# Separable convolution with batch norm, then a ring-ordered recurrent tanh scan

A Trainium2 kernel in raw Bass, and a series of changes to it. Each change is traced through the code, then its result is given.

The first phase walks ticks over 112 image rows: TensorE transposes `x`, ScalarE applies the ReLU and the centre tap, VectorE adds the other eight depthwise taps, and TensorE forms the pointwise output and the hidden pre-activation. GpSimd scatters these two into `s_x` and `s_pre`, in the order in which the second phase visits pixels. The second phase walks 897 tiles of `SEQ`: SP loads `pre_t` and `x_t`, TensorE adds the neighbour term in one of six PSUM banks, ScalarE takes the tanh, VectorE dots it with `w2_row` and `finish` writes `o_t`, which GpSimd scatters to `out`. Per part and level, VectorE forms neighbour sums in `neighbours`, TensorE transposes them in `turn`, and the result goes to `s_rows` for the tiles of the next level. Counting semaphores, all written by hand, order the engines and guard the ring slots.

## The inputs

The reference program's inputs, by name, type and shape:

~~~text
x: float32 [32, 56, 56, 256]
L0_conv_dw_kernel: float32 [3, 3, 1, 256]
L0_conv_dw_bias: float32 [256]
L0_conv_pw_kernel: float32 [1, 1, 256, 256]
L0_conv_pw_bias: float32 [256]
L0_conv_gamma: float32 [256]
L0_conv_beta: float32 [256]
L0_conv_moving_mean: float32 [256]
L0_conv_moving_var: float32 [256]
L1_conv_w1: float32 [512, 512]
L1_conv_b1: float32 [512]
L1_conv_w2: float32 [512]
L1_conv_b2: float32 []
L1_conv_w_y: float32 [256]
~~~

## The kernel

This version passes the check below.

~~~python
import numpy as np
from contextlib import ExitStack
import concourse.bass as bass
from concourse import mybir
B, H, W, C = 32, 56, 56, 256
HID = 512
P = 128
CK = C // P
EPS = 1e-3
NB = 16
HALVES = B // NB
WI = P // NB
T = W // WI
COLS = W * NB
PADX = 2
RROW = (W + 2 * PADX) * NB
DROW = (W + 2) * NB
NROW = (W + 1) * NB
ROWS = HALVES * H
PAIRS = ROWS // 2
HPAIRS = H // 2
R_SLOTS, D_SLOTS, X_SLOTS, U_SLOTS, N_SLOTS = 6, 6, 2, 3, 2
XO_SLOTS, EO_SLOTS = 4, 4
PART_TILES = (4, 3)
CONV_AT = 0
ROW_AT = 21
HID_LAG = 6
FIRST_TICK = -20
TILES1 = ROWS * T
LAST_TICK = TILES1 - 1 + ROW_AT + HID_LAG + 3
CONV_TAPS = [(0, 0), (0, 1), (0, 2), (1, 0), (1, 2), (2, 0), (2, 1), (2, 2)]
RINGS = H // 2
Q = P // B
GROUPS = RINGS // Q
LEVELS = 8 * RINGS
STAGE_LEVELS = LEVELS // GROUPS
TILES = 1 + sum(STAGE_LEVELS * (GROUPS - s) for s in range(GROUPS))
WRAP_LEVEL = 6
PAD = 7
WIN = 7
HIST = PAD + LEVELS + 1
OUT_OF_RANGE = B * H * W
PRE_SLOTS, XT_SLOTS, OUT_SLOTS, BANKS, AHEAD = 6, 8, 4, 6, 4
X_BEHIND = 4
V_ROWS = 4
def ring_point(r, i):
    if i < 0 or i >= max(1, 8 * r):
        return None
    if r == 0:
        return H // 2, W // 2
    e, k = divmod(i, 2 * r)
    y, x = ((-r, -r + k), (-r + k, r), (r, r - k), (r - k, -r))[e]
    y, x = y + H // 2, x + W // 2
    return (y, x) if 0 <= y < H and 0 <= x < W else None
def live(level):
    return GROUPS - level // STAGE_LEVELS
def ring_of(g, q):
    return RINGS - Q + 1 - Q * g + q
def tile_sequence():
    seq = [(0, GROUPS)]
    for level in range(LEVELS):
        seq += [(level, g) for g in range(live(level) - 1, -1, -1)]
    return seq
SEQ = tile_sequence()
TILE_AT = {at: c for c, at in enumerate(SEQ)}
def held(c):
    level, g = SEQ[c]
    qs = [q for q in range(Q) if ring_of(g, q) >= 0 and ring_point(ring_of(g, q), level) is not None]
    assert qs and qs == list(range(qs[0], qs[-1] + 1))
    return qs[0], qs[-1] + 1
def groups_of(part, level):
    n = live(level)
    return (n // 2, n) if part == 0 else (0, n // 2)
def part_of(level, g):
    return 0 if g >= live(level) // 2 else 1
def coef_layout():
    at_in, at_own, o_in, o_own = {}, {}, 0, 0
    for level in range(LEVELS - 1):
        for part in range(2):
            g0, g1 = groups_of(part, level + 1)
            if g1 > g0:
                at_in[part, level], at_own[part, level] = o_in, o_own
                o_in += (g1 - g0 + 1) * WIN
                o_own += g1 - g0
    return at_in, at_own, o_in, o_own
AT_IN, AT_OWN, N_IN, N_OWN = coef_layout()
def wrap_of(level):
    r = (level + 2) // 8
    assert 8 * r == level + 2
    q = (r - 1) % Q
    g = (RINGS - Q + 1 + q - r) // Q
    assert ring_of(g, q) == r and g == live(level) - 1 and live(level + 1) == live(level)
    return g, q
def shape_tables():
    where = {ring_point(r, i): (r, i) for r in range(RINGS + 1) for i in range(max(1, 8 * r))
             if ring_point(r, i) is not None}
    assert len(where) == H * W
    img = np.arange(B)
    at_group = {ring_of(g, q): (g, q) for g in range(GROUPS + 1) for q in range(Q)}
    store_row = np.full((P, TILES), OUT_OF_RANGE, np.int32)
    for c, (level, g) in enumerate(SEQ):
        for q in range(*held(c)):
            y, x = ring_point(ring_of(g, q), level)
            store_row[B * q:B * (q + 1), c] = (img * H + y) * W + x
    wave_row = np.zeros((P, TILES1), np.int32)
    for h in range(HALVES):
        for y in range(H):
            for w in range(W):
                r, i = where[y, w]
                g, q = at_group[r]
                t, wl = divmod(w, WI)
                b16 = np.arange(NB)
                wave_row[wl * NB + b16, (h * H + y) * T + t] = TILE_AT[i, g] * P + q * B + 2 * b16 + h
    assert len(np.unique(wave_row)) == wave_row.size
    coef_in = np.zeros((P, N_IN), np.float32)
    coef_own = np.zeros((P, N_OWN), np.float32)
    wrap = np.zeros((P, 2, LEVELS // 8), np.float32)
    for level in range(LEVELS - 1):
        t = level + 1
        for r in range(1, RINGS + 1):
            if ring_point(r, t) is None:
                continue
            g, q = at_group[r]
            part = part_of(t, g)
            g0 = groups_of(part, t)[0]
            y, x = ring_point(r, t)
            near = [where[p] for p in ((y - 1, x), (y + 1, x), (y, x - 1), (y, x + 1)) if p in where]
            for r2, i2 in [p for p in near if p < (r, t)]:
                g2, q2 = at_group[r2]
                rows = slice(B * q2, B * (q2 + 1))
                if t == 8 * r - 1 and i2 == 0:
                    assert level % 8 == WRAP_LEVEL and wrap_of(level) == (g, q)
                    wrap[rows, 0 if r2 == r else 1, level // 8] = 1.0 / len(near)
                    continue
                d = t - i2
                if r2 == r:
                    assert d == 1
                    coef_own[rows, AT_OWN[part, level] + g - g0] = 1.0 / len(near)
                else:
                    assert r2 == r - 1 and 1 <= d <= WIN and g2 - g == (q == 0)
                    coef_in[rows, AT_IN[part, level] + (g2 - g0) * WIN + WIN - d] = 1.0 / len(near)
    part_i = np.arange(P)
    sel = np.zeros((P, V_ROWS + 2), np.float32)
    for i in range(V_ROWS):
        sel[:, i] = ((part_i < 3 * B) & (part_i % B == i)) | (part_i == 3 * B) | (part_i == 3 * B + 1)
    sel[:, V_ROWS] = part_i == 3 * B
    sel[:, V_ROWS + 1] = part_i == 3 * B + 1
    shift = np.zeros((P, 2, P), np.float32)
    shift[part_i[:P - B], 0, part_i[:P - B] + B] = 1.0
    shift[part_i[P - B:], 1, part_i[P - B:] - (P - B)] = 1.0
    return store_row, wave_row, coef_in, coef_own, wrap, sel, shift
TABLES = ("store_row", "wave_row", "coef_in", "coef_own", "wrap", "sel", "shift")
def pair_ops(k):
    return CK * len([ky for ky, kx in CONV_TAPS if 0 <= k % HPAIRS + ky - 1 < HPAIRS])
CONV_BEFORE = [sum(pair_ops(m) for m in range(k)) for k in range(PAIRS + 1)]
def conv_done_for(k_last):
    return CONV_BEFORE[k_last + 1]
def top_taps_done(k):
    return CONV_BEFORE[k] + (3 * CK if k % HPAIRS else 0)
def relu_needed(k, ky):
    return 2 * CK * (k + ky)
def row_at_tick(tick):
    R, n = divmod(tick - ROW_AT, T)
    return (R, n) if 0 <= R < ROWS else (None, n)
def build(nc, x, dwk, dwb, pwk, pwb, gamma, beta, mmean, mvar, w1, b1, w2, b2, wy,
          store_row, wave_row, coef_in, coef_own, wrap, sel, shift, s_pre, s_x, out):
    f32, f32r = mybir.dt.float32, mybir.dt.float32r
    bf16, i32 = mybir.dt.bfloat16, mybir.dt.int32
    ALU = mybir.AluOpType
    ACT = mybir.ActivationFunctionType
    AX = mybir.AxisListType
    ctx = ExitStack()
    with ctx:
        def sb(name, shape, dt=f32):
            return ctx.enter_context(nc.sbuf_tensor(name, shape, dt))
        def sem(name):
            return ctx.enter_context(nc.semaphore(name))
        relu_rows = sb("relu_rows", [P, R_SLOTS, CK, RROW])
        dw_rows = sb("dw_rows", [P, D_SLOTS, CK, DROW])
        near = sb("near", [P, N_SLOTS, CK, NROW])
        u_hi = sb("u_hi", [P, U_SLOTS, 2 * CK, HID], f32r)
        u_lo = sb("u_lo", [P, U_SLOTS, 2 * CK, HID], f32r)
        x_tok = sb("x_tok", [P, X_SLOTS, T * C])
        w_hi = sb("w_hi", [P, 2 * CK, HID], f32r)
        w_lo = sb("w_lo", [P, 2 * CK, HID], f32r)
        pw = sb("pw", [P, CK, C])
        ident = sb("ident", [P, P])
        xo = sb("xo", [P, XO_SLOTS, C])
        eo = sb("eo", [P, EO_SLOTS, HID])
        wave_idx = sb("wave_idx", [P, TILES1], i32)
        taps = sb("taps", [P, CK, 9])
        dwb_c = sb("dwb_c", [P, CK])
        bias_rows = sb("bias_rows", [P, C], bf16)
        pick = sb("pick", [P, P], bf16)
        v_rows = sb("v_rows", [P, HID])
        sel_sb = sb("sel_sb", [P, V_ROWS + 2])
        b2_col = sb("b2_col", [P, 1])
        psum = ctx.enter_context(nc.psum_tensor("psum", [P, 8, 512], f32))
        x_ps = psum[:, 0:2 * CK, :].rearrange("p (c a) n -> p c (a n)", c=CK)
        class Region:
            def __init__(self, flat, size):
                self.flat, self.size, self.at = flat, size, 0
            def take(self, size):
                a = self.flat[:, self.at:self.at + size]
                self.at += size
                assert self.at <= self.size
                return a
        in_relu = Region(relu_rows[:, :, :, :].rearrange("p a b c -> p (a b c)"), R_SLOTS * CK * RROW)
        coef_in_sb = in_relu.take(N_IN)
        coef_own_sb = in_relu.take(N_OWN)
        wrap_sb = in_relu.take(2 * (LEVELS // 8)).rearrange("p (k n) -> p k n", k=2)
        in_near = Region(near[:, :, :, :].rearrange("p a b c -> p (a b c)"), N_SLOTS * CK * NROW)
        hist = in_near.take((GROUPS + 1) * HIST).rearrange("p (g n) -> p g n", g=GROUPS + 1)
        shift_sb = in_near.take(2 * P).rearrange("p (k n) -> p k n", k=2)
        win = [in_near.take((GROUPS + 1) * WIN).rearrange("p (g n) -> p g n", n=WIN) for _ in range(2)]
        own = [in_near.take(3 * B) for _ in range(2)]
        inner = [in_near.take(3 * B + 1) for _ in range(2)]
        in_dw = Region(dw_rows[:, :, :, :].rearrange("p a b c -> p (a b c)"), D_SLOTS * CK * DROW)
        pre_t = in_dw.take(PRE_SLOTS * HID).rearrange("p (k n) -> p k n", k=PRE_SLOTS)
        x_t = in_dw.take(XT_SLOTS * C).rearrange("p (k n) -> p k n", k=XT_SLOTS)
        o_t = in_dw.take(OUT_SLOTS * C).rearrange("p (k n) -> p k n", k=OUT_SLOTS)
        store_idx = in_dw.take(TILES).bitcast(i32)
        w2_row = in_dw.take(HID)
        wy_row = in_dw.take(C)
        in_uhi = Region(u_hi[:, :, :, :].rearrange("p a b c -> p (a b c)"), U_SLOTS * 2 * CK * HID)
        v_sel = in_uhi.take(V_ROWS * HID).rearrange("p (k n) -> p k n", k=V_ROWS)
        s_rows = in_uhi.take(2 * P).rearrange("p (k n) -> p k n", k=2)
        su = Region(relu_rows[:, :, :, :].rearrange("p a b c -> p (a b c)"), R_SLOTS * CK * RROW)
        gam, bet, mme, mva, pwb_r, inv, cst, t0, t1 = (su.take(C) for _ in range(9))
        w1a = su.take(CK * HID).rearrange("p (k n) -> p k n", k=CK)
        w1b = su.take(CK * HID).rearrange("p (k n) -> p k n", k=CK)
        pw_t = su.take(CK * C).rearrange("p (k n) -> p k n", k=CK)
        cst_b = su.take(CK * P).rearrange("p (k n) -> p k n", k=CK)
        wy_b = su.take(CK * P).rearrange("p (k n) -> p k n", k=CK)
        wy_s = su.take(C)
        b1_r = su.take(HID)
        brow, brow2 = su.take(C), su.take(C)
        be = su.take(HID)
        tmp_r = u_hi[:, 0, 0:2, :]
        x_in = [sem(f"x_in{i}") for i in range(X_SLOTS)]
        wts_in = sem("wts_in")
        setup_pe, setup_v, setup_a, setup_p = sem("setup_pe"), sem("setup_v"), sem("setup_a"), sem("setup_p")
        x_transposed = sem("x_transposed")
        row_ready = sem("row_ready")
        centre_ready = sem("centre_ready")
        conv_step = sem("conv_step")
        near_step = sem("near_step")
        hi_ready = sem("hi_ready")
        lo_ready = sem("lo_ready")
        xp_ready = sem("xp_ready")
        xp_copied = sem("xp_copied")
        hid_ready = sem("hid_ready")
        hid_copied = sem("hid_copied")
        x_stored = [sem(f"x_stored{i}") for i in range(XO_SLOTS)]
        e_stored = [sem(f"e_stored{i}") for i in range(EO_SLOTS)]
        tabs_in = sem("tabs_in")
        rows_in = sem("rows_in")
        cleared = sem("cleared")
        pre_clear = sem("pre_clear")
        v_ready = sem("v_ready")
        pre_in = [sem(f"pre_in{i}") for i in range(PRE_SLOTS)]
        xt_in = [sem(f"xt_in{i}") for i in range(XT_SLOTS)]
        passed = sem("passed")
        pre_ready = sem("pre_ready")
        th_ready = sem("th_ready")
        y_ready = sem("y_ready")
        win_ready = sem("win_ready")
        in_ready = sem("in_ready")
        own_ready = sem("own_ready")
        s_turned = sem("s_turned")
        hi_row = sem("hi_row")
        s_ready = sem("s_ready")
        out_ready = sem("out_ready")
        tile_out = [sem(f"tile_out{i}") for i in range(OUT_SLOTS)]
        x_v = x.rearrange("b h (w t) c -> h b w (t c)", t=T)
        out_rows = out.rearrange("b h w c -> (b h w) c")
        def pair_rows(ring, k, c, col):
            return ring[:, 2 * (k % 3):2 * (k % 3) + 2, c, col:col + COLS]
        def near_slot(h, y):
            return near[:, (h * (H + 1) + y + 1) % N_SLOTS, :, :]
        def near_sum(R):
            return near_slot(R // H, R % H - 1)[:, :, NB:NB + COLS]
        def part_cols(part):
            a = sum(PART_TILES[:part]) * P
            return a, PART_TILES[part] * P
        block = ctx.enter_context(nc.Block())
        @block.sync
        def _(sp):
            bc = lambda a, n: a.partition_broadcast(P)
            loads = [
                (gam, bc(gamma, C)), (bet, bc(beta, C)), (mme, bc(mmean, C)), (mva, bc(mvar, C)),
                (pwb_r, bc(pwb, C)), (wy_s, bc(wy, C)), (b1_r, bc(b1, HID)), (b2_col[:, :], bc(b2, 1)),
                (pw[:, :, :], pwk.rearrange("a b (k p) n -> p (a b k) n", p=P)),
                (w1a, w1[0:C, :].rearrange("(k p) n -> p k n", p=P)),
                (w1b, w1[C:2 * C, :].rearrange("(k p) n -> p k n", p=P)),
                (wave_idx[:, :], wave_row), (sel_sb[:, :], sel),
            ]
            for dst, src in loads:
                sp.dma_start(dst, src).then_inc(wts_in, 16)
            for k in range(CK):
                sp.dma_start(taps[:, k, :], dwk.rearrange("a b o (k p) -> k p (a b o)", p=P)[k],
                             allow_slow_non_contiguous=True).then_inc(wts_in, 16)
            sp.dma_start(dwb_c[:, :], dwb.rearrange("(k p) -> p k", p=P),
                         allow_slow_non_contiguous=True).then_inc(wts_in, 16)
            for R in range(ROWS):
                if R >= X_SLOTS:
                    sp.wait_ge(x_transposed, CK * (R - X_SLOTS + 1))
                sp.dma_start(x_tok[:, R % X_SLOTS, :],
                             x_v[R % H, R // H:B:HALVES, :, :]).then_inc(x_in[R % X_SLOTS], 16)
            sp.wait_ge(conv_step, CONV_BEFORE[PAIRS])
            sp.dma_start(coef_in_sb, coef_in).then_inc(tabs_in, 16)
            sp.dma_start(coef_own_sb, coef_own).then_inc(tabs_in, 16)
            sp.dma_start(wrap_sb, wrap).then_inc(tabs_in, 16)
            sp.wait_ge(lo_ready, 4 * ROWS)
            sp.dma_start(shift_sb, shift).then_inc(tabs_in, 16)
            sp.wait_ge(xp_ready, TILES1)
            sp.dma_start(store_idx, store_row).then_inc(rows_in, 16)
            sp.dma_start(w2_row, w2.partition_broadcast(P)).then_inc(rows_in, 16)
            sp.dma_start(wy_row, wy.partition_broadcast(P)).then_inc(rows_in, 16)
            for i in range(XO_SLOTS):
                sp.wait_ge(x_stored[i], 16 * (TILES1 // XO_SLOTS))
            for i in range(EO_SLOTS):
                sp.wait_ge(e_stored[i], 16 * (TILES1 // EO_SLOTS))
            sp.wait_ge(pre_clear, 1)
            for n in range(TILES + X_BEHIND):
                c = n
                if c < TILES:
                    q0, q1 = held(c)
                    if c >= PRE_SLOTS:
                        sp.wait_ge(passed, c - PRE_SLOTS + 1)
                    sp.dma_start(pre_t[B * q0:B * q1, c % PRE_SLOTS, :],
                                 s_pre[c * P + B * q0:c * P + B * q1, :]).then_inc(pre_in[c % PRE_SLOTS], 16)
                c = n - X_BEHIND
                if c >= 0:
                    q0, q1 = held(c)
                    if c >= XT_SLOTS:
                        sp.wait_ge(out_ready, c - XT_SLOTS + 1)
                    sp.dma_start(x_t[B * q0:B * q1, c % XT_SLOTS, :],
                                 s_x[c * P + B * q0:c * P + B * q1, :]).then_inc(xt_in[c % XT_SLOTS], 16)
        @block.gpsimd
        def _(pool):
            pool.memset(ident[:, :], 0.0).then_inc(setup_p, 1)
            pool.memset(pick[:, :], 0.0)
            pool.memset(bias_rows[:, :], 0.0)
            pool.memset(dw_rows[:, :, :, :], 0.0).then_inc(setup_p, 1)
            pool.wait_ge(setup_p, 2)
            pool.affine_select(out=ident[:, :], in_=ident[:, :], compare_op=ALU.not_equal, fill=1.0,
                               base=0, pattern=[[-1, P]], channel_multiplier=1).then_inc(setup_p, 1)
            pool.wait_ge(setup_v, SETUP_V)
            pool.memset(relu_rows[:, :, :, :], 0.0).then_inc(setup_p, 1)
            for tick in range(FIRST_TICK, LAST_TICK + 1):
                n = tick - ROW_AT - 2
                if 0 <= n < TILES1:
                    pool.wait_ge(xp_copied, n + 1)
                    pool.indirect_dma_start(s_x, bass.IndirectOffsetOnAxis(wave_idx[:, n:n + 1], 0),
                                            xo[:, n % XO_SLOTS, :], None, bounds_check=TILES * P - 1,
                                            oob_is_err=False).then_inc(x_stored[n % XO_SLOTS], 16)
                n = tick - ROW_AT - HID_LAG - 2
                if 0 <= n < TILES1:
                    pool.wait_ge(hid_copied, n + 1)
                    pool.indirect_dma_start(s_pre, bass.IndirectOffsetOnAxis(wave_idx[:, n:n + 1], 0),
                                            eo[:, n % EO_SLOTS, :], None, bounds_check=TILES * P - 1,
                                            oob_is_err=False).then_inc(e_stored[n % EO_SLOTS], 16)
            pool.wait_ge(lo_ready, 4 * ROWS)
            pool.memset(hist, 0.0)
            for part in range(2):
                pool.memset(own[part], 0.0)
                last = pool.memset(inner[part], 0.0)
            last.then_inc(cleared, 1)
            pool.wait_ge(rows_in, 48)
            for c in range(TILES):
                pool.wait_ge(out_ready, c + 1)
                pool.indirect_dma_start(out_rows, bass.IndirectOffsetOnAxis(store_idx[:, c:c + 1], 0),
                                        o_t[:, c % OUT_SLOTS, :], None, bounds_check=OUT_OF_RANGE - 1,
                                        oob_is_err=False).then_inc(tile_out[c % OUT_SLOTS], 16)
            for i in range(OUT_SLOTS):
                pool.wait_ge(tile_out[i], 16 * len(range(i, TILES, OUT_SLOTS)))
        @block.scalar
        def _(act):
            act.wait_ge(setup_v, 1)
            act.activation(t1, t0, ACT.Sqrt).then_inc(setup_a, 1)
            act.wait_ge(setup_p, 4)
            for tick in range(FIRST_TICK, LAST_TICK + 1):
                n = tick - ROW_AT - HID_LAG - 1
                if 0 <= n < TILES1:
                    act.wait_ge(hid_ready, n + 1)
                    if n >= EO_SLOTS:
                        act.wait_ge(e_stored[n % EO_SLOTS], 16 * (n // EO_SLOTS))
                    act.activation(eo[:, n % EO_SLOTS, :], psum[:, 4 + n % 2, :], ACT.Copy).then_inc(hid_copied, 1)
                n = tick - ROW_AT - 1
                if 0 <= n < TILES1:
                    act.wait_ge(xp_ready, n + 1)
                    if n >= XO_SLOTS:
                        act.wait_ge(x_stored[n % XO_SLOTS], 16 * (n // XO_SLOTS))
                    act.activation(xo[:, n % XO_SLOTS, :], psum[:, 6 + n % 2, 0:C], ACT.Copy).then_inc(xp_copied, 1)
                R, n = row_at_tick(tick)
                if R is not None and n in (0, 3, 4, 5):
                    part, second = divmod((0, None, None, 1, 2, 3)[n], 2)
                    a, size = part_cols(part)
                    slot = (2 * R + part) % U_SLOTS
                    if second:
                        act.wait_ge(near_step, NEAR_DONE[R])
                        src = near_sum(R)[:, :, a:a + size]
                    else:
                        act.wait_ge(conv_step, conv_done_for(R // 2))
                        src = dw_rows[:, R % D_SLOTS, :, NB + a:NB + a + size]
                        back = 2 * R + part - U_SLOTS
                        if back >= 0:
                            act.wait_ge(hid_ready, back // 2 * T + (T if back % 2 else PART_TILES[0]))
                            act.wait_ge(lo_ready, 2 * back + 2)
                    act.activation(u_hi[:, slot, CK * second:CK * second + CK, 0:size], src,
                                   ACT.Copy).then_inc(hi_ready, 1)
                k, n = divmod(tick + 6, 2 * T)
                if n in (0, 2) and 0 <= k < PAIRS:
                    c = n // 2
                    act.wait_ge(row_ready, 2 * CK * (k + 1))
                    if k >= 3 and c == 0:
                        act.wait_ge(xp_ready, 2 * T * (k - 2))
                        act.wait_ge(lo_ready, 4 * 2 * (k - 2))
                    act.activation(pair_rows(dw_rows, k, c, NB), pair_rows(relu_rows, k, c, PADX * NB),
                                   ACT.Identity, bias=dwb_c[:, c:c + 1],
                                   scale=taps[:, c, 4:5]).then_inc(centre_ready, 1)
                r, n = divmod(tick + 19, T)
                if n in (0, 3) and 0 <= r < ROWS:
                    c = n // 3
                    act.wait_ge(x_transposed, CK * r + c + 1)
                    if r >= R_SLOTS and r % 2 == 0 and c == 0:
                        act.wait_ge(conv_step, top_taps_done(r // 2 - 2))
                    act.activation(relu_rows[:, r % R_SLOTS, c, PADX * NB:PADX * NB + COLS].rearrange(
                                       "p (w t b) -> p t b w", t=T, b=NB),
                                   x_ps[:, c, 0:COLS].rearrange("p (t b w) -> p t b w", b=NB, w=WI),
                                   ACT.Relu).then_inc(row_ready, 1)
            act.wait_ge(hid_ready, TILES1)
            for i in range(V_ROWS):
                last = act.activation(v_sel[:, i, :], v_rows[:, :], ACT.Copy, scale=sel_sb[:, i:i + 1])
            last.then_inc(v_ready, 1)
            for c in range(TILES):
                act.wait_ge(pre_ready, c + 1)
                act.activation(psum[:, c % BANKS, :], psum[:, c % BANKS, :], ACT.Tanh).then_inc(th_ready, 1)
                for part, level in HIGH_ROWS_AT.get(c, ()):
                    n = S_COUNT[part, level]
                    act.wait_ge(s_turned, n)
                    act.activation(s_rows[0:96, part, :], psum[0:96, BANKS + part, 0:P], ACT.Copy).then_inc(hi_row, 1)
        @block.vector
        def _(dve):
            done = [0]
            def link(ins):
                done[0] += 1
                ins.then_inc(setup_v, 1)
                dve.wait_ge(setup_v, done[0])
            dve.wait_ge(wts_in, 16 * N_W)
            link(dve.tensor_scalar(t0, mva, EPS, None, ALU.add))
            dve.wait_ge(setup_a, 1)
            link(dve.reciprocal(inv, t1))
            link(dve.tensor_tensor(inv, inv, t0, ALU.mult))
            link(dve.tensor_tensor(t1, t1, inv, ALU.add))
            link(dve.tensor_scalar(t1, t1, 0.5, None, ALU.mult))
            link(dve.reciprocal(inv, t1))
            link(dve.tensor_tensor(inv, inv, gam, ALU.mult))
            for k in range(CK):
                link(dve.tensor_tensor(pw[:, k, :], pw[:, k, :], inv, ALU.mult))
            link(dve.tensor_tensor(cst, pwb_r, mme, ALU.subtract))
            link(dve.tensor_tensor(cst, cst, inv, ALU.mult))
            link(dve.tensor_tensor(cst, cst, bet, ALU.add))
            dve.wait_ge(setup_p, 3)
            for p in (0, 32, 64):
                link(dve.memset(pick[p:p + 1, :], 1.0))
            assert done[0] == SETUP_CST
            dve.wait_ge(setup_pe, 1)
            link(dve.tensor_copy(pw_t[:, 0, :], psum[:, 1, 0:C]))
            link(dve.tensor_copy(pw_t[:, 1, :], psum[:, 1, C:2 * C]))
            link(dve.tensor_copy(cst_b, psum[:, 2, 0:C].rearrange("p (k n) -> p k n", k=CK)))
            link(dve.tensor_copy(wy_b, psum[:, 2, C:2 * C].rearrange("p (k n) -> p k n", k=CK)))
            assert done[0] == SETUP_T
            dve.wait_ge(setup_pe, 2)
            for k in range(CK):
                link(dve.tensor_copy(w_hi[:, k, :], psum[:, 2 + k, :]))
                link(dve.tensor_tensor(w_lo[:, k, :], psum[:, 2 + k, :], w_hi[:, k, :].bitcast(f32), ALU.subtract))
            for k in range(CK):
                link(dve.tensor_scalar(be, psum[:, 4 + k, :], 0.25, None, ALU.mult))
                link(dve.tensor_copy(w_hi[:, CK + k, :], be))
                link(dve.tensor_tensor(w_lo[:, CK + k, :], be, w_hi[:, CK + k, :].bitcast(f32), ALU.subtract))
            dve.wait_ge(setup_pe, 3)
            link(dve.tensor_tensor(be, b1_r, psum[:, 7, :], ALU.add))
            link(dve.tensor_copy(tmp_r[:, 0, :], psum[:, 6, :]))
            link(dve.tensor_copy(tmp_r[:, 1, :], be))
            v_hi, b_hi = tmp_r[:, 0, :].bitcast(f32), tmp_r[:, 1, :].bitcast(f32)
            for p in (0, 64):
                link(dve.tensor_copy(v_rows[p:p + 32, :], v_hi[p:p + 32, :]))
            link(dve.tensor_tensor(v_rows[32:64, :], psum[32:64, 6, :], v_hi[32:64, :], ALU.subtract))
            link(dve.tensor_tensor(be, be, b_hi, ALU.subtract))
            link(dve.tensor_scalar(v_rows[96:128, :], b_hi[96:128, :], sel_sb[96:128, V_ROWS:V_ROWS + 1],
                                   None, ALU.mult))
            link(dve.scalar_tensor_tensor(out=v_rows[96:128, :], in0=be[96:128, :],
                                          scalar=sel_sb[96:128, V_ROWS + 1:V_ROWS + 2], in1=v_rows[96:128, :],
                                          op0=ALU.mult, op1=ALU.add))
            link(dve.tensor_copy(brow, cst))
            for i, p in enumerate((0, 32, 64)):
                link(dve.tensor_copy(bias_rows[p:p + 1, :], brow[p:p + 1, :]))
                if i < 2:
                    for p2 in (0, 32, 64)[i + 1:]:
                        link(dve.tensor_copy(bias_rows[p2:p2 + 1, :], brow[p2:p2 + 1, :]))
                        link(dve.tensor_tensor(brow2[p2:p2 + 1, :], brow[p2:p2 + 1, :],
                                               bias_rows[p2:p2 + 1, :], ALU.subtract))
                        link(dve.tensor_copy(brow[p2:p2 + 1, :], brow2[p2:p2 + 1, :]))
            assert done[0] == SETUP_V
            near_ops = 0
            for tick in range(FIRST_TICK, LAST_TICK + 1):
                k, n = divmod(tick - CONV_AT, 2 * T)
                if 0 <= k < PAIRS:
                    total = pair_ops(k)
                    used = [tap for tap in CONV_TAPS if 0 <= k % HPAIRS + tap[0] - 1 < HPAIRS]
                    for i in range(total * n // (2 * T), total * (n + 1) // (2 * T)):
                        (ky, kx), c = used[i // CK], i % CK
                        dst = pair_rows(dw_rows, k, c, NB)
                        if i < CK:
                            dve.wait_ge(centre_ready, CK * k + c + 1)
                        else:
                            dve.wait_ge(conv_step, CONV_BEFORE[k] + i - CK + 1)
                        if c == 0 and (i == 0 or used[i // CK - 1][0] != ky):
                            dve.wait_ge(row_ready, relu_needed(k, ky))
                        dve.scalar_tensor_tensor(out=dst, in0=pair_rows(relu_rows, k + ky - 1, c, 2 * kx * NB),
                                                 scalar=taps[:, c, 3 * ky + kx:3 * ky + kx + 1], in1=dst,
                                                 op0=ALU.mult, op1=ALU.add).then_inc(conv_step, 1)
                R, n = row_at_tick(tick)
                if R is None:
                    continue
                h, y = divmod(R, H)
                if n == 0 and y < H - 1:
                    if R:
                        dve.wait_ge(lo_ready, 4 * R)
                    dve.wait_ge(conv_step, conv_done_for((R + 1) // 2))
                    dve.tensor_tensor(near_slot(h, y), dw_rows[:, R % D_SLOTS, :, 0:NROW],
                                      dw_rows[:, (R + 1) % D_SLOTS, :, NB:NB + NROW], ALU.add).then_inc(near_step, 1)
                    near_ops += 1
                if n == 1:
                    dve.wait_ge(near_step, near_ops)
                    if y == 0:
                        a = dw_rows[:, R % D_SLOTS, :, 2 * NB:2 * NB + COLS]
                    else:
                        a = near_slot(h, y - 1)[:, :, NB:NB + COLS]
                    if y == H - 1:
                        b = dw_rows[:, R % D_SLOTS, :, 0:COLS]
                    else:
                        b = near_slot(h, y)[:, :, 0:COLS]
                    dve.tensor_tensor(near_sum(R), a, b, ALU.add).then_inc(near_step, 1)
                    near_ops += 1
                if n == 2:
                    dve.wait_ge(near_step, near_ops)
                    full = near_sum(R)
                    if y in (0, H - 1):
                        dve.tensor_scalar(full, full, 4.0 / 3.0, None, ALU.mult).then_inc(near_step, 1)
                        near_ops += 1
                        dve.wait_ge(near_step, near_ops)
                    ends = full.rearrange("p c (w b) -> p c w b", b=NB)[:, :, 0:W:W - 1, :]
                    dve.tensor_scalar(ends, ends, 1.5 if y in (0, H - 1) else 4.0 / 3.0, None,
                                      ALU.mult).then_inc(near_step, 1)
                    near_ops += 1
                    assert near_ops == NEAR_DONE[R]
                if n >= 3:
                    part, second = divmod(n - 3, 2)
                    a, size = part_cols(part)
                    slot = (2 * R + part) % U_SLOTS
                    if second:
                        src = near_sum(R)[:, :, a:a + size]
                    else:
                        src = dw_rows[:, R % D_SLOTS, :, NB + a:NB + a + size]
                    dve.wait_ge(hi_ready, 4 * R + n - 2)
                    at = CK * second
                    dve.tensor_tensor(u_lo[:, slot, at:at + CK, 0:size], src,
                                      u_hi[:, slot, at:at + CK, 0:size].bitcast(f32),
                                      ALU.subtract).then_inc(lo_ready, 1)
            dve.wait_ge(xp_ready, TILES1)
            for i in range(PRE_SLOTS):
                last = dve.memset(pre_t[:, i, :], 0.0)
            last.then_inc(pre_clear, 1)
            dve.wait_ge(hid_ready, TILES1)
            for part in range(2):
                dve.memset(s_rows[0:96, part, :].bitcast(f32), 0.0)
                last = dve.memset(s_rows[96:128, part, :].bitcast(f32), 1.0)
            last.then_inc(s_ready, 1)
            dve.wait_ge(tabs_in, 64)
            dve.wait_ge(rows_in, 48)
            dve.wait_ge(cleared, 1)
            def y_of(c):
                level, g = SEQ[c]
                return hist[:, g, PAD + level:PAD + level + 1]
            def dot(c):
                dve.wait_ge(th_ready, c + 1)
                bank = psum[:, c % BANKS, :]
                dve.tensor_tensor_reduce(out=bank, in0=bank, in1=w2_row, scale=1.0, scalar=b2_col[:, 0:1],
                                         op0=ALU.mult, op1=ALU.add, accum_out=y_of(c)).then_inc(y_ready, 1)
            def finish(c):
                dve.wait_ge(y_ready, c + 1)
                dve.wait_ge(xt_in[c % XT_SLOTS], 16 * (c // XT_SLOTS + 1))
                if c >= OUT_SLOTS:
                    dve.wait_ge(tile_out[c % OUT_SLOTS], 16 * (c // OUT_SLOTS))
                dve.scalar_tensor_tensor(out=o_t[:, c % OUT_SLOTS, :], in0=wy_row, scalar=y_of(c),
                                         in1=x_t[:, c % XT_SLOTS, :], op0=ALU.mult,
                                         op1=ALU.add).then_inc(out_ready, 1)
            own_ops, in_ops = 0, 0
            def blocks(ap, i, n):
                return ap[:, 0:3 * B].rearrange("p (k n) -> p k n", k=3)[:, :, i:i + n]
            def thrice(ap, n):
                return ap.rearrange("p (o n) -> p o n", o=1).broadcast_to([P, 3, n])
            def neighbours(part, level, c):
                nonlocal own_ops, in_ops
                g0, g1 = groups_of(part, level + 1)
                n = g1 - g0
                at_in, at_own = AT_IN[part, level], AT_OWN[part, level]
                dve.wait_ge(y_ready, c + 1)
                dve.tensor_tensor(win[part][:, 0:n + 1, :], hist[:, g0:g1 + 1, level + 1:level + 1 + WIN],
                                  coef_in_sb[:, at_in:at_in + (n + 1) * WIN].rearrange("p (g w) -> p g w", w=WIN),
                                  ALU.mult).then_inc(win_ready, 1)
                dve.tensor_tensor(blocks(own[part], 0, n),
                                  thrice(hist[:, g0:g1, PAD + level:PAD + level + 1].rearrange("p g o -> p (g o)"), n),
                                  thrice(coef_own_sb[:, at_own:at_own + n], n), ALU.mult).then_inc(own_ready, 1)
                own_ops += 1
                dve.wait_ge(win_ready, S_COUNT[part, level])
                dve.tensor_reduce(blocks(inner[part], 0, n + 1),
                                  win[part][:, 0:n + 1, :].rearrange("p (o g) w -> p o g w", o=1).broadcast_to(
                                      [P, 3, n + 1, WIN]), axis=AX.X, op=ALU.add).then_inc(in_ready, 1)
                in_ops += 1
                if level % 8 == WRAP_LEVEL:
                    g, q = wrap_of(level)
                    if part_of(level + 1, g) == part:
                        body = level // 8
                        dve.wait_ge(own_ready, own_ops)
                        dve.scalar_tensor_tensor(out=blocks(own[part], g - g0, 1),
                                                 in0=thrice(hist[:, g, PAD:PAD + 1], 1),
                                                 scalar=wrap_sb[:, 0, body:body + 1],
                                                 in1=blocks(own[part], g - g0, 1), op0=ALU.mult,
                                                 op1=ALU.add).then_inc(own_ready, 1)
                        own_ops += 1
                        s = g if q else g + 1
                        dve.wait_ge(in_ready, in_ops)
                        dve.scalar_tensor_tensor(out=blocks(inner[part], s - g0, 1),
                                                 in0=thrice(hist[:, s, PAD:PAD + 1], 1),
                                                 scalar=wrap_sb[:, 1, body:body + 1],
                                                 in1=blocks(inner[part], s - g0, 1), op0=ALU.mult,
                                                 op1=ALU.add).then_inc(in_ready, 1)
                        in_ops += 1
                assert (own_ops, in_ops) == SUMS_DONE[part, level]
            def sum_rows(part, level):
                turned = psum[:, BANKS + part, 0:P]
                n = S_COUNT[part, level]
                dve.wait_ge(hi_row, n)
                dve.tensor_tensor(s_rows[64:96, part, :], turned[64:96, :],
                                  s_rows[64:96, part, :].bitcast(f32), ALU.subtract).then_inc(s_ready, 1)
            for c in range(TILES):
                dot(c)
                if c:
                    finish(c - 1)
                for part, level in SUM_ROWS_AT.get(c, ()):
                    sum_rows(part, level)
                for part, level in NEIGHBOURS_AT.get(c, ()):
                    neighbours(part, level, c)
                for part, level in SUM_ROWS_NOW.get(c, ()):
                    sum_rows(part, level)
            finish(TILES - 1)
        @block.tensor
        def _(pe):
            pe.wait_ge(setup_v, SETUP_CST)
            for k in range(CK):
                for m in range(CK):
                    pe.transpose(psum[:, 1, C * m + P * k:C * m + P * (k + 1)], pw[:, k, P * m:P * (m + 1)], ident[:, :])
            for k in range(CK):
                pe.transpose(psum[:, 2, P * k:P * (k + 1)], cst[:, P * k:P * (k + 1)], ident[:, :])
                last = pe.transpose(psum[:, 2, C + P * k:C + P * (k + 1)], wy_s[:, P * k:P * (k + 1)], ident[:, :])
            last.then_inc(setup_pe, 1)
            pe.wait_ge(setup_v, SETUP_T)
            for bank, rhs in ((2, w1a), (4, w1b)):
                for k in range(CK):
                    for m in range(CK):
                        last = pe.matmul(psum[:, bank + k, :], pw_t[:, m, P * k:P * (k + 1)], rhs[:, m, :],
                                         start=m == 0, stop=m == CK - 1)
            last.then_inc(setup_pe, 1)
            for m in range(CK):
                pe.matmul(psum[:, 6, :], wy_b[:, m, :], w1b[:, m, :], start=m == 0, stop=m == CK - 1)
            for rhs in (w1a, w1b):
                for m in range(CK):
                    last = pe.matmul(psum[:, 7, :], cst_b[:, m, :], rhs[:, m, :], start=rhs is w1a and m == 0,
                                     stop=rhs is w1b and m == CK - 1)
            last.then_inc(setup_pe, 1)
            pe.wait_ge(setup_v, SETUP_V)
            for tick in range(FIRST_TICK, LAST_TICK + 1):
                r, n = divmod(tick + 20, T)
                if n in (0, 3) and 0 <= r < ROWS:
                    c = n // 3
                    if c == 0:
                        pe.wait_ge(x_in[r % X_SLOTS], 16 * (r // X_SLOTS + 1))
                    if r:
                        pe.wait_ge(row_ready, CK * (r - 1) + c + 1)
                    for t in range(T):
                        last = pe.transpose(x_ps[:, c, P * t:P * (t + 1)],
                                            x_tok[:, r % X_SLOTS, t * C + c * P:t * C + (c + 1) * P], ident[:, :])
                    last.then_inc(x_transposed, 1)
                n = tick - ROW_AT
                if 0 <= n < TILES1:
                    R, t = divmod(n, T)
                    pe.wait_ge(conv_step, conv_done_for(R // 2))
                    if n >= 2:
                        pe.wait_ge(xp_copied, n - 1)
                    bank = psum[:, 6 + n % 2, 0:C]
                    pe.matmul(bank, pick[:, :], bias_rows[:, :], start=True, stop=False)
                    for c in range(CK):
                        last = pe.matmul(bank, dw_rows[:, R % D_SLOTS, c, NB + P * t:NB + P * (t + 1)], pw[:, c, :],
                                         start=False, stop=c == CK - 1)
                    last.then_inc(xp_ready, 1)
                n = tick - ROW_AT - HID_LAG
                if 0 <= n < TILES1:
                    R, t = divmod(n, T)
                    part = 0 if t < PART_TILES[0] else 1
                    slot = (2 * R + part) % U_SLOTS
                    at = P * (t - PART_TILES[0] * part)
                    pe.wait_ge(lo_ready, 4 * R + 2 * part + 2)
                    if n >= 2:
                        pe.wait_ge(hid_copied, n - 1)
                    bank = psum[:, 4 + n % 2, :]
                    for k in range(2 * CK):
                        hi, lo = u_hi[:, slot, k, at:at + P], u_lo[:, slot, k, at:at + P]
                        pe.matmul(bank, hi, w_hi[:, k, :], start=k == 0, stop=False)
                        pe.matmul(bank, hi, w_lo[:, k, :], start=False, stop=False)
                        last = pe.matmul(bank, lo, w_hi[:, k, :], start=False, stop=k == 2 * CK - 1)
                    last.then_inc(hid_ready, 1)
            pe.wait_ge(hid_copied, TILES1)
            pe.wait_ge(xp_copied, TILES1)
            def hand_over(c):
                pe.wait_ge(pre_in[c % PRE_SLOTS], 16 * (c // PRE_SLOTS + 1))
                if c >= BANKS:
                    pe.wait_ge(y_ready, c - BANKS + 1)
                pe.matmul(psum[:, c % BANKS, :], ident[:, :], pre_t[:, c % PRE_SLOTS, :], start=True,
                          stop=False).then_inc(passed, 1)
            def add_sums(c):
                level, g = SEQ[c]
                part = part_of(level, g) if c else 0
                row = g - groups_of(part, level)[0] if c else 0
                if level and c:
                    pe.wait_ge(s_ready, 1 + S_COUNT[part, level - 1])
                pe.matmul(psum[:, c % BANKS, :], s_rows[:, part, :], v_sel[:, row, :], start=False,
                          stop=True).then_inc(pre_ready, 1)
            def turn(part, level):
                a, b = own[part], inner[part]
                t = psum[0:96, BANKS + part, 0:P]
                own_n, in_n = SUMS_DONE[part, level]
                pe.wait_ge(own_ready, own_n)
                pe.wait_ge(in_ready, in_n)
                pe.matmul(t, a, ident[:, :], start=True, stop=False)
                pe.matmul(t, b[:, 0:3 * B], shift_sb[:, 0, :], start=False, stop=False)
                pe.matmul(t, b[:, 1:3 * B + 1], shift_sb[:, 1, :], start=False, stop=True).then_inc(s_turned, 1)
            pe.wait_ge(s_ready, 1)
            pe.wait_ge(v_ready, 1)
            pe.wait_ge(tabs_in, 64)
            pe.wait_ge(cleared, 1)
            for c in range(AHEAD):
                hand_over(c)
            for c in range(TILES):
                if c + AHEAD < TILES:
                    hand_over(c + AHEAD)
                add_sums(c)
                for part, level in TURN_AT.get(c, ()):
                    turn(part, level)
def sums_order():
    neighbours, turns, high, rows_late, rows_now, count, done = {}, {}, {}, {}, {}, {}, {}
    own_n = in_n = n = 0
    order = []
    for level in range(LEVELS - 1):
        for part in range(2):
            g0, g1 = groups_of(part, level + 1)
            if g1 == g0:
                continue
            last = TILE_AT[level, g0]
            use = TILE_AT[level + 1, g1 - 1]
            order.append((last, part, level, use))
    for last, part, level, use in sorted(order):
        n += 1
        count[part, level] = n
        own_n, in_n = own_n + 1, in_n + 1
        if level % 8 == WRAP_LEVEL and part_of(level + 1, wrap_of(level)[0]) == part:
            own_n, in_n = own_n + 1, in_n + 1
        done[part, level] = own_n, in_n
        neighbours.setdefault(last, []).append((part, level))
        turns.setdefault(min(last + 2, use - 1), []).append((part, level))
        late = min(last + 1, use - 1)
        high.setdefault(min(last + 2, use - 1), []).append((part, level))
        (rows_now if late == last else rows_late).setdefault(late, []).append((part, level))
    return neighbours, turns, high, rows_late, rows_now, count, done
NEIGHBOURS_AT, TURN_AT, HIGH_ROWS_AT, SUM_ROWS_AT, SUM_ROWS_NOW, S_COUNT, SUMS_DONE = sums_order()
NEAR_DONE = [sum(2 + (y < H - 1) + (y in (0, H - 1)) for y in (r % H for r in range(R + 1))) for R in range(ROWS)]
N_W = 16
SETUP_CST = 1 + 6 + CK + 3 + 3
SETUP_T = SETUP_CST + 4
SETUP_V = SETUP_T + 2 * CK + 3 * CK + 3 + 2 + 1 + 1 + 2 + 1 + (1 + 6) + (1 + 3) + 1
_INPUTS = ["x", "L0_conv_dw_kernel", "L0_conv_dw_bias", "L0_conv_pw_kernel", "L0_conv_pw_bias",
           "L0_conv_gamma", "L0_conv_beta", "L0_conv_moving_mean", "L0_conv_moving_var",
           "L1_conv_w1", "L1_conv_b1", "L1_conv_w2", "L1_conv_b2", "L1_conv_w_y"]
def kernel(**inputs):
    import concourse.bacc as bacc
    from concourse.bass_utils import run_bass_kernel_spmd
    nc = bacc.Bacc("TRN2", target_bir_lowering=False, num_devices=1)
    arrays, aps = {}, []
    named = [(n, np.ascontiguousarray(inputs[n])) for n in _INPUTS]
    named = [(n, a.reshape(1) if a.ndim == 0 else a) for n, a in named]
    named += list(zip(TABLES, shape_tables()))
    for n, a in named:
        arrays[n] = a
        aps.append(nc.dram_tensor(n, a.shape, mybir.dt.from_np(a.dtype), kind="ExternalInput").ap())
    s_pre = nc.dram_tensor("s_pre", (TILES * P, HID), mybir.dt.float32, kind="Internal").ap()
    s_x = nc.dram_tensor("s_x", (TILES * P, C), mybir.dt.float32, kind="Internal").ap()
    out = nc.dram_tensor("out", (B, H, W, C), mybir.dt.float32, kind="ExternalOutput").ap()
    build(nc, *aps, s_pre, s_x, out)
    r = run_bass_kernel_spmd(nc, [arrays], core_ids=[0])
    return r.results[0]["out"]
~~~

## The check

Each version is built for the chip and then run in the instruction-level simulator with its race detector on. The run must end, and the outputs must be finite and agree with the reference within bounds. A version can fail by a data race (a PSUM bank conflict among them), a semaphore race, a deadlock, NaN or inf, wrong values, a read of memory that it has not written, or a refusal by the build. The simulator fills memory that was never written with NaN and refuses most reads of bytes that still belong to an earlier tile.

## Change 1, to the kernel above

~~~diff
--- before.py
+++ after.py
@@ -322,21 +322,16 @@
             for i in range(EO_SLOTS):
                 sp.wait_ge(e_stored[i], 16 * (TILES1 // EO_SLOTS))
             sp.wait_ge(pre_clear, 1)
-            for n in range(TILES + X_BEHIND):
-                c = n
-                if c < TILES:
-                    q0, q1 = held(c)
-                    if c >= PRE_SLOTS:
-                        sp.wait_ge(passed, c - PRE_SLOTS + 1)
-                    sp.dma_start(pre_t[B * q0:B * q1, c % PRE_SLOTS, :],
-                                 s_pre[c * P + B * q0:c * P + B * q1, :]).then_inc(pre_in[c % PRE_SLOTS], 16)
-                c = n - X_BEHIND
-                if c >= 0:
-                    q0, q1 = held(c)
-                    if c >= XT_SLOTS:
-                        sp.wait_ge(out_ready, c - XT_SLOTS + 1)
-                    sp.dma_start(x_t[B * q0:B * q1, c % XT_SLOTS, :],
-                                 s_x[c * P + B * q0:c * P + B * q1, :]).then_inc(xt_in[c % XT_SLOTS], 16)
+            for c in range(TILES):
+                q0, q1 = held(c)
+                if c >= PRE_SLOTS:
+                    sp.wait_ge(passed, c - PRE_SLOTS + 1)
+                sp.dma_start(pre_t[B * q0:B * q1, c % PRE_SLOTS, :],
+                             s_pre[c * P + B * q0:c * P + B * q1, :]).then_inc(pre_in[c % PRE_SLOTS], 16)
+                if c >= XT_SLOTS:
+                    sp.wait_ge(out_ready, c - XT_SLOTS + 1)
+                sp.dma_start(x_t[B * q0:B * q1, c % XT_SLOTS, :],
+                             s_x[c * P + B * q0:c * P + B * q1, :]).then_inc(xt_in[c % XT_SLOTS], 16)
         @block.gpsimd
         def _(pool):
             pool.memset(ident[:, :], 0.0).then_inc(setup_p, 1)
~~~

The change merges SP's two staggered load streams, so that each tile's `x_t` load is issued directly after its `pre_t` load instead of `X_BEHIND` tiles later. Two things are to be checked: whether every `out_ready` wait that now precedes the next `pre_t` load can be met by tiles already loaded, and whether each `x_t` slot has been read by `finish` before it is reloaded.

After issuing `pre_t` for tile `c`, SP waits for `out_ready` to reach `c - XT_SLOTS + 1`, that is `c - 7`. `finish(c - 8)` supplies that count in VectorE pass `c - 7`, directly behind `dot(c - 7)`. That dot needs `add_sums(c - 7)`, which TensorE issues after `hand_over(c - 3)`. A `sum_rows` in a pass up to `c - 8` needs a `turn` and a ScalarE copy no more than one pass later, so pass `c - 7` again. `hand_over(c - 3)` itself awaits only its own load and `dot(c - 9)`, and the `o_t` slot awaits the scatter of tile `c - 12`. The furthest load needed is `pre_t` of `c - 3`; SP has already issued through `c`, so the wait is met.

Tiles `c` and `c - 8` share an `x_t` slot, read only by `finish`. VectorE's queue is strict FIFO (the Trainium skill, "PSUM — Partial Sum Buffer"), so the count `c - 7` covers `finish(0)` to `finish(c - 8)`. The old reader is done, each `xt_in` semaphore has one load in flight, and `finish(c)` awaits `16 * (c // XT_SLOTS + 1)`, its own load.

Verdict: it passes the check.

Result: the version passed the check.

## Change 2, to the kernel above

~~~diff
--- before.py
+++ after.py
@@ -42,6 +42,7 @@
 OUT_OF_RANGE = B * H * W
 PRE_SLOTS, XT_SLOTS, OUT_SLOTS, BANKS, AHEAD = 6, 8, 4, 6, 4
 X_BEHIND = 4
+PROD_SLOTS = 2
 V_ROWS = 4
 def ring_point(r, i):
     if i < 0 or i >= max(1, 8 * r):
@@ -218,6 +219,7 @@
         in_dw = Region(dw_rows[:, :, :, :].rearrange("p a b c -> p (a b c)"), D_SLOTS * CK * DROW)
         pre_t = in_dw.take(PRE_SLOTS * HID).rearrange("p (k n) -> p k n", k=PRE_SLOTS)
         x_t = in_dw.take(XT_SLOTS * C).rearrange("p (k n) -> p k n", k=XT_SLOTS)
+        prod = in_dw.take(PROD_SLOTS * C).rearrange("p (k n) -> p k n", k=PROD_SLOTS)
         o_t = in_dw.take(OUT_SLOTS * C).rearrange("p (k n) -> p k n", k=OUT_SLOTS)
         store_idx = in_dw.take(TILES).bitcast(i32)
         w2_row = in_dw.take(HID)
@@ -270,7 +272,8 @@
         s_turned = sem("s_turned")
         hi_row = sem("hi_row")
         s_ready = sem("s_ready")
-        out_ready = sem("out_ready")
+        prod_ready = sem("prod_ready")
+        out_ready = [sem("out_ready_dve"), sem("out_ready_pool")]
         tile_out = [sem(f"tile_out{i}") for i in range(OUT_SLOTS)]
         x_v = x.rearrange("b h (w t) c -> h b w (t c)", t=T)
         out_rows = out.rearrange("b h w c -> (b h w) c")
@@ -334,7 +337,7 @@
                 if c >= 0:
                     q0, q1 = held(c)
                     if c >= XT_SLOTS:
-                        sp.wait_ge(out_ready, c - XT_SLOTS + 1)
+                        sp.wait_ge(out_ready[c % 2], (c - XT_SLOTS) // 2 + 1)
                     sp.dma_start(x_t[B * q0:B * q1, c % XT_SLOTS, :],
                                  s_x[c * P + B * q0:c * P + B * q1, :]).then_inc(xt_in[c % XT_SLOTS], 16)
         @block.gpsimd
@@ -369,7 +372,14 @@
             last.then_inc(cleared, 1)
             pool.wait_ge(rows_in, 48)
             for c in range(TILES):
-                pool.wait_ge(out_ready, c + 1)
+                if c % 2:
+                    pool.wait_ge(prod_ready, c // 2 + 1)
+                    pool.wait_ge(xt_in[c % XT_SLOTS], 16 * (c // XT_SLOTS + 1))
+                    if c >= OUT_SLOTS:
+                        pool.wait_ge(tile_out[c % OUT_SLOTS], 16 * (c // OUT_SLOTS))
+                    pool.tensor_tensor(o_t[:, c % OUT_SLOTS, :], prod[:, c // 2 % PROD_SLOTS, :],
+                                       x_t[:, c % XT_SLOTS, :], ALU.add).then_inc(out_ready[1], 1)
+                pool.wait_ge(out_ready[c % 2], c // 2 + 1)
                 pool.indirect_dma_start(out_rows, bass.IndirectOffsetOnAxis(store_idx[:, c:c + 1], 0),
                                         o_t[:, c % OUT_SLOTS, :], None, bounds_check=OUT_OF_RANGE - 1,
                                         oob_is_err=False).then_inc(tile_out[c % OUT_SLOTS], 16)
@@ -434,13 +444,24 @@
             for i in range(V_ROWS):
                 last = act.activation(v_sel[:, i, :], v_rows[:, :], ACT.Copy, scale=sel_sb[:, i:i + 1])
             last.then_inc(v_ready, 1)
+            def product(c):
+                level, g = SEQ[c]
+                act.wait_ge(y_ready, c + 1)
+                if c // 2 >= PROD_SLOTS:
+                    act.wait_ge(out_ready[1], c // 2 - PROD_SLOTS + 1)
+                act.activation(prod[:, c // 2 % PROD_SLOTS, :], wy_row, ACT.Copy,
+                               scale=hist[:, g, PAD + level:PAD + level + 1]).then_inc(prod_ready, 1)
+            act.wait_ge(rows_in, 48)
             for c in range(TILES):
                 act.wait_ge(pre_ready, c + 1)
                 act.activation(psum[:, c % BANKS, :], psum[:, c % BANKS, :], ACT.Tanh).then_inc(th_ready, 1)
+                if c > 1 and c % 2:
+                    product(c - 2)
                 for part, level in HIGH_ROWS_AT.get(c, ()):
                     n = S_COUNT[part, level]
                     act.wait_ge(s_turned, n)
                     act.activation(s_rows[0:96, part, :], psum[0:96, BANKS + part, 0:P], ACT.Copy).then_inc(hi_row, 1)
+            product(TILES - 2)
         @block.vector
         def _(dve):
             done = [0]
@@ -597,7 +618,7 @@
                     dve.wait_ge(tile_out[c % OUT_SLOTS], 16 * (c // OUT_SLOTS))
                 dve.scalar_tensor_tensor(out=o_t[:, c % OUT_SLOTS, :], in0=wy_row, scalar=y_of(c),
                                          in1=x_t[:, c % XT_SLOTS, :], op0=ALU.mult,
-                                         op1=ALU.add).then_inc(out_ready, 1)
+                                         op1=ALU.add).then_inc(out_ready[0], 1)
             own_ops, in_ops = 0, 0
             def blocks(ap, i, n):
                 return ap[:, 0:3 * B].rearrange("p (k n) -> p k n", k=3)[:, :, i:i + n]
@@ -644,6 +665,8 @@
             def sum_rows(part, level):
                 turned = psum[:, BANKS + part, 0:P]
                 n = S_COUNT[part, level]
+                dve.wait_ge(s_turned, n)
+                dve.tensor_copy(s_rows[0:96, part, :], turned[0:96, :]).then_inc(hi_row, 1)
                 dve.wait_ge(hi_row, n)
                 dve.tensor_tensor(s_rows[64:96, part, :], turned[64:96, :],
                                   s_rows[64:96, part, :].bitcast(f32), ALU.subtract).then_inc(s_ready, 1)
@@ -657,6 +680,7 @@
                     neighbours(part, level, c)
                 for part, level in SUM_ROWS_NOW.get(c, ()):
                     sum_rows(part, level)
+            assert TILES % 2
             finish(TILES - 1)
         @block.tensor
         def _(pe):
~~~

The change adds a ScalarE `product` and a GpSimd add for odd tiles, splits `out_ready` in two, and puts a copy into `s_rows` in `sum_rows`. Two things are to be checked: whether each tile's `o_t` slot has one writer and `out_ready[0]` counts even tiles only, and whether `s_rows[0:96]` is written and `hi_row` raised once per sum.

GpSimd now writes `o_t[:, c % OUT_SLOTS, :]` for every odd tile. VectorE still calls `finish(c - 1)` under `if c:`, so `finish` writes all 897 tiles and raises `out_ready[0]` for each. Take tile 1. `finish(1)` stands in VectorE pass 2, behind `dot(2)`. GpSimd's add awaits `prod_ready` at 1 and `xt_in[1]` at 16. `product(1)` awaits `y_ready` at 2, which `dot(1)` supplies; the tanh of tile 3 before it reaches no further, since `hand_over(7)` also awaits 2. GpSimd's wait at tile 0 reaches no further than `finish(0)`. Nothing orders `finish(1)` against the add, and both write slot 1: a data race. `finish(1)` also lifts `out_ready[0]` to 2, the count that releases the scatter of tile 2.

`sum_rows` holds a second fault: ScalarE keeps its copy, so `s_rows[0:96]` has two writers and `hi_row` rises twice per sum. The first sum belongs to tile 4, so those copies stand in VectorE pass 5 and ScalarE pass 6. Both come behind the tanh of tile 5, which ScalarE issues after `product(1)`, and VectorE's also behind `finish(4)`, which awaits tile 0's scatter. The `o_t` conflict is met first.

Verdict: it fails with a data race.

Result: the version failed with a data race.

~~~text
RaceCondition: Single-core race (core 0)
WRITE(dw_rows) without proper synchronization with prior op WRITE(dw_rows) which is DVE instruction #1727, but this WRITE is only synchronized with DVE instructions through #1724.
Prior Instruction I-30121 : DVE TensorScalarPtr wait:S[xt_in1]>=16 out=[dt.float32@dw_rows_set+5888:[[11136, 128], [1, 256]]] in=[dt.float32@dw_rows_set+8065:[[11136, 128], [1, 256]], dt.float32@near_set+1399:[[3648, 128], [1, 1]], dt.float32@dw_rows_set+3328:[[11136, 128], [1, 256]]] op0=AluOpType.mult reverse0=False op1=AluOpType.add reverse1=False apply_transpose=False is_tensor_scalar_addr=False is_scalar_tensor_tensor=True is_tensor_tensor_scan=False negate_second_output=False  update:S[out_ready_dve]++1
[cut]
~~~

## Change 3, to the kernel above

~~~diff
--- before.py
+++ after.py
@@ -42,6 +42,7 @@
 OUT_OF_RANGE = B * H * W
 PRE_SLOTS, XT_SLOTS, OUT_SLOTS, BANKS, AHEAD = 6, 8, 4, 6, 4
 X_BEHIND = 4
+PROD_SLOTS = 2
 V_ROWS = 4
 def ring_point(r, i):
     if i < 0 or i >= max(1, 8 * r):
@@ -218,6 +219,7 @@
         in_dw = Region(dw_rows[:, :, :, :].rearrange("p a b c -> p (a b c)"), D_SLOTS * CK * DROW)
         pre_t = in_dw.take(PRE_SLOTS * HID).rearrange("p (k n) -> p k n", k=PRE_SLOTS)
         x_t = in_dw.take(XT_SLOTS * C).rearrange("p (k n) -> p k n", k=XT_SLOTS)
+        prod = in_dw.take(PROD_SLOTS * C).rearrange("p (k n) -> p k n", k=PROD_SLOTS)
         o_t = in_dw.take(OUT_SLOTS * C).rearrange("p (k n) -> p k n", k=OUT_SLOTS)
         store_idx = in_dw.take(TILES).bitcast(i32)
         w2_row = in_dw.take(HID)
@@ -270,7 +272,8 @@
         s_turned = sem("s_turned")
         hi_row = sem("hi_row")
         s_ready = sem("s_ready")
-        out_ready = sem("out_ready")
+        prod_ready = sem("prod_ready")
+        out_ready = [sem("out_ready_dve"), sem("out_ready_pool")]
         tile_out = [sem(f"tile_out{i}") for i in range(OUT_SLOTS)]
         x_v = x.rearrange("b h (w t) c -> h b w (t c)", t=T)
         out_rows = out.rearrange("b h w c -> (b h w) c")
@@ -334,7 +337,7 @@
                 if c >= 0:
                     q0, q1 = held(c)
                     if c >= XT_SLOTS:
-                        sp.wait_ge(out_ready, c - XT_SLOTS + 1)
+                        sp.wait_ge(out_ready[c % 2], (c - XT_SLOTS) // 2 + 1)
                     sp.dma_start(x_t[B * q0:B * q1, c % XT_SLOTS, :],
                                  s_x[c * P + B * q0:c * P + B * q1, :]).then_inc(xt_in[c % XT_SLOTS], 16)
         @block.gpsimd
@@ -369,7 +372,14 @@
             last.then_inc(cleared, 1)
             pool.wait_ge(rows_in, 48)
             for c in range(TILES):
-                pool.wait_ge(out_ready, c + 1)
+                if c % 2:
+                    pool.wait_ge(prod_ready, c // 2 + 1)
+                    pool.wait_ge(xt_in[c % XT_SLOTS], 16 * (c // XT_SLOTS + 1))
+                    if c >= OUT_SLOTS:
+                        pool.wait_ge(tile_out[c % OUT_SLOTS], 16 * (c // OUT_SLOTS))
+                    pool.tensor_tensor(o_t[:, c % OUT_SLOTS, :], prod[:, c // 2 % PROD_SLOTS, :],
+                                       x_t[:, c % XT_SLOTS, :], ALU.add).then_inc(out_ready[1], 1)
+                pool.wait_ge(out_ready[c % 2], c // 2 + 1)
                 pool.indirect_dma_start(out_rows, bass.IndirectOffsetOnAxis(store_idx[:, c:c + 1], 0),
                                         o_t[:, c % OUT_SLOTS, :], None, bounds_check=OUT_OF_RANGE - 1,
                                         oob_is_err=False).then_inc(tile_out[c % OUT_SLOTS], 16)
@@ -434,13 +444,24 @@
             for i in range(V_ROWS):
                 last = act.activation(v_sel[:, i, :], v_rows[:, :], ACT.Copy, scale=sel_sb[:, i:i + 1])
             last.then_inc(v_ready, 1)
+            def product(c):
+                level, g = SEQ[c]
+                act.wait_ge(y_ready, c + 1)
+                if c // 2 >= PROD_SLOTS:
+                    act.wait_ge(out_ready[1], c // 2 - PROD_SLOTS + 1)
+                act.activation(prod[:, c // 2 % PROD_SLOTS, :], wy_row, ACT.Copy,
+                               scale=hist[:, g, PAD + level:PAD + level + 1]).then_inc(prod_ready, 1)
+            act.wait_ge(rows_in, 48)
             for c in range(TILES):
                 act.wait_ge(pre_ready, c + 1)
                 act.activation(psum[:, c % BANKS, :], psum[:, c % BANKS, :], ACT.Tanh).then_inc(th_ready, 1)
+                if c > 1 and c % 2:
+                    product(c - 2)
                 for part, level in HIGH_ROWS_AT.get(c, ()):
                     n = S_COUNT[part, level]
                     act.wait_ge(s_turned, n)
                     act.activation(s_rows[0:96, part, :], psum[0:96, BANKS + part, 0:P], ACT.Copy).then_inc(hi_row, 1)
+            product(TILES - 2)
         @block.vector
         def _(dve):
             done = [0]
@@ -597,7 +618,7 @@
                     dve.wait_ge(tile_out[c % OUT_SLOTS], 16 * (c // OUT_SLOTS))
                 dve.scalar_tensor_tensor(out=o_t[:, c % OUT_SLOTS, :], in0=wy_row, scalar=y_of(c),
                                          in1=x_t[:, c % XT_SLOTS, :], op0=ALU.mult,
-                                         op1=ALU.add).then_inc(out_ready, 1)
+                                         op1=ALU.add).then_inc(out_ready[0], 1)
             own_ops, in_ops = 0, 0
             def blocks(ap, i, n):
                 return ap[:, 0:3 * B].rearrange("p (k n) -> p k n", k=3)[:, :, i:i + n]
@@ -649,7 +670,7 @@
                                   s_rows[64:96, part, :].bitcast(f32), ALU.subtract).then_inc(s_ready, 1)
             for c in range(TILES):
                 dot(c)
-                if c:
+                if c % 2:
                     finish(c - 1)
                 for part, level in SUM_ROWS_AT.get(c, ()):
                     sum_rows(part, level)
@@ -657,6 +678,7 @@
                     neighbours(part, level, c)
                 for part, level in SUM_ROWS_NOW.get(c, ()):
                     sum_rows(part, level)
+            assert TILES % 2
             finish(TILES - 1)
         @block.tensor
         def _(pe):
~~~

The change leaves even tiles to VectorE's `finish` and gives odd tiles to a ScalarE `product` and a GpSimd add, with one `out_ready` semaphore per parity. Two things are to be checked: whether the waits in `product`, `sum_rows` and the GpSimd loop can always be met without a cycle, and whether the per-parity counts guard every reuse of `prod`, `x_t` and `o_t`.

In an odd ScalarE pass `c`, `product(c - 2)` awaits `dot(c - 2)` and GpSimd's add of tile `c - 6`. VectorE reaches that dot after `sum_rows` of passes up to `c - 3`, whose `hi_row` copies stand in ScalarE passes up to `c - 2`. The add needs `product(c - 6)` from pass `c - 4` and, before it on GpSimd, `finish(c - 7)` from VectorE pass `c - 6`. A `sum_rows` in pass `j` awaits a ScalarE copy no later than pass `j + 1`, behind at most `product(j - 1)`, which needs `dot(j - 1)` and the add of `j - 5`. SP at step `n` awaits tile `n - 12`, which needs `pre_t` only through `n - 6`. Every wait points backwards.

With `TILES` at 897, odd passes and the closing call finish 449 even tiles; `product` covers 448 odd ones. Product `i` awaits `i - 1` adds, so add `i - 2` has read its `prod` slot. `(c - XT_SLOTS) // 2 + 1` counts through tile `c - 8`, the same parity and `x_t` slot. `o_t` slots 0 and 2 belong to VectorE, 1 and 3 to GpSimd, and both writers await the scatter of `c - 4`. The region holds 8321 of 11136 words.

Verdict: it passes the check.

Result: the version passed the check.
